# A change to a kernel

A Trainium2 kernel in raw Bass. Each change is traced through the code before it is run; then its result is given, and at the end why.

## The inputs

From the reference program:

~~~python
kernel_name = 'mk_adj_resnorm_d2_adj_r2_5c8205'
~~~

The reference program's inputs, by name, type and shape:

~~~text
x: float32 [2048, 256]
adj: int32 [2048, 2048]
nodemask: int32 [2048]
L0_gnn_h_target: float32 [2048, 256]
L0_gnn_ln1_scale: float32 [256]
L0_gnn_ln1_bias: float32 [256]
L0_gnn_Wq: float32 [256, 256]
L0_gnn_bq: float32 [256]
L0_gnn_Wk: float32 [256, 256]
L0_gnn_bk: float32 [256]
L0_gnn_Wv: float32 [256, 256]
L0_gnn_bv: float32 [256]
L0_gnn_Wo: float32 [256, 256]
L0_gnn_bo: float32 [256]
L0_gnn_ln2_scale: float32 [256]
L0_gnn_ln2_bias: float32 [256]
L0_gnn_W1: float32 [256, 1024]
L0_gnn_W2: float32 [1024, 256]
L1_gnn_W_w: float32 [256, 256]
L1_gnn_W_b: float32 [256]
L1_gnn_a: float32 [64, 1]
~~~

## The kernel

This version passes the check below. Parts that the changes do not touch are left out, as marked.

~~~python
import concourse.bass as bass
from concourse import mybir
from contextlib import ExitStack
P = 128
N = 2048
D = 256
H = 8
HD = D // H
NT = N // P
NC = D // P
FF = 4 * D
NF = FF // P
VW = HD + 1
PAIRS = NT // 2
NU = NT * NT
NV = NU + 6
NS = 2 * H
EPS = 1e-5
NEG = -1e30
EMPTY = -1e29
SLOPE = 0.2
# ... lines 22 to 28 stand in the diff
        def sb(name, shape, dt=f32):
            return ctx.enter_context(nc.sbuf_tensor(name, shape, dt))
        def pb(name, shape):
            return ctx.enter_context(nc.psum_tensor(name, shape, f32))
        def sem(name):
            return ctx.enter_context(nc.semaphore(name))
        xs = sb("xs", [P, NT, D])
        ht = sb("ht", [P, NT, D])
        krows = sb("krows", [P, NT, D])
        vrows = sb("vrows", [P, NT, H * VW])
        qT = sb("qT", [P, NT, NC, P])
        macc = sb("macc", [P, NT, H])
        vmean = sb("vmean", [P, D])
        k_dram = [nc.dram_tensor(f"k_dram{l}", (N, D), f32).ap() for l in range(2)]
        v_dram = [nc.dram_tensor(f"v_dram{l}", (N, H * VW), f32).ap() for l in range(2)]
# ... lines 44 to 59 left out
        s1c = sb("s1c", [P, NC])
        b1c = sb("b1c", [P, NC])
        bqc = sb("bqc", [P, NC])
        bhc = sb("bhc", [P, NC])
        nmi = sb("nmi", [P, NT], i32)
        tm = sb("tm", [P, NT])
        identf = sb("identf", [P, P])
        identb = sb("identb", [P, P], bf16)
        negi = sb("negi", [P, 4, P], bf16)
        onesm = sb("onesm", [P, P])
# ... lines 70 to 78 stand in the diff
        mrow = sb("mrow", [P, NU + 1], i32)
        invalid = sb("invalid", [P, NU + 1])
        tile4 = sb("tile4", [1, NU // 2 + 1, 4], i32)
        col4 = sb("col4", [1, NU // 2, 4], i32)
# ... lines 83 to 99 stand in the diff
        incl = sb("incl", [P, NT])
        tmp16 = sb("tmp16", [P, 2, NT])
        inclq = sb("inclq", [P, 3])
        t3 = sb("t3", [1, 1])
        xn = [sb(f"xn{r}", [P, 2, D]) for r in range(2)]
        hT = [sb(f"hT{r}", [P, 2, NC, P]) for r in range(2)]
        bhm = sb("bhm", [P, NC, P])
        ctx, group = ExitStack(), ctx
# ... lines 108 to 116 stand in the diff
        t0 = sb("t0", [1, NV])
        t1 = sb("t1", [1, NV])
        t2 = sb("t2", [1, NV])
        ctx.close()
# ... lines 121 to 123 left out
        Oacc = sb("Oacc", [P, NT, H * VW])
        ctx = ExitStack()
        urow = [sb(f"urow{r}", [P, 2], i32) for r in range(2)]
        vrow = [sb(f"vrow{r}", [P, 1], i32) for r in range(2)]
        uinv = [sb(f"uinv{r}", [P, 1]) for r in range(2)]
        Kg = [sb(f"Kg{r}", [P, D]) for r in range(2)]
        Vg = [sb(f"Vg{r}", [P, H * VW]) for r in range(2)]
        Mg = [sb(f"Mg{r}", [P, P], i32) for r in range(2)]
        Mb = [sb(f"Mb{r}", [P, P], bf16) for r in range(2)]
        qz = [sb(f"qz{r}", [P, H, P]) for r in range(2)]
        KTs = [sb(f"KTs{r}", [P, D]) for r in range(2)]
        Z = [sb(f"Z{r}", [P, H * P]) for r in range(2)]
        Y = sb("Y", [P, H * P])
        Pr = [sb(f"Pr{r}", [P, H * P]) for r in range(2)]
        PTs = [sb(f"PTs{r}", [P, H * P]) for r in range(2)]
        mu = sb("mu", [P, H])
        old = [sb(f"old{r}", [P, H]) for r in range(2)]
        dm = [sb(f"dm{r}", [P, H]) for r in range(2)]
        ea = [sb(f"ea{r}", [P, H]) for r in range(2)]
        ctx.close()
        ctx = ExitStack()
# ... lines 145 to 152 stand in the diff
        y = sb("y", [P, 2, D])
        yx = sb("yx", [P, 2, D])
        ctxT = sb("ctxT", [P, 2, NC, P])
        yT = sb("yT", [P, NC, 2, P])
# ... lines 157 to 162 left out
        pS = [pb(f"pS{r}", [P, H * P]) for r in range(2)]
        pPT = pb("pPT", [P, H * P])
        pKT = pb("pKT", [P, 512])
        pO = pb("pO", [P, 512])
        ld_x, ld_h, ld_w, ld_small = sem("ld_x"), sem("ld_h"), sem("ld_w"), sem("ld_small")
        ld_late = sem("ld_late")
        adj_ld = [sem(f"adj_ld{r}") for r in range(AR)]
        adj_used, consts, dconsts, waug = sem("adj_used"), sem("consts"), sem("dconsts"), sem("waug")
        ve_ready, rstd_ready = sem("ve_ready"), sem("rstd_ready")
        xn_ready, xn_used, ht_done = sem("xn_ready"), sem("xn_used"), sem("ht_done")
        tx_ready, hT_ready, hT_used = sem("tx_ready"), sem("hT_ready"), sem("hT_used")
        kvp_ready, kv_done = sem("kvp_ready"), sem("kv_done")
        qp_ready, q_done = sem("qp_ready"), sem("q_done")
        kv_stored = [sem("kv_stored0"), sem("kv_stored1")]
        any_ready, pos_ready, pay_ready = sem("any_ready"), sem("pos_ready"), sem("pay_ready")
        oh_ready, oh_used, idx_ready = sem("oh_ready"), sem("oh_used"), sem("idx_ready")
        done_ready, rows_ready = sem("done_ready"), sem("rows_ready")
# ... lines 180 to 183 left out
        S = []
        for l in range(2):
            S.append({n: sem(f"{n}_{l}") for n in (
                "k_got0", "k_got1", "v_got0", "v_got1", "m_got0", "m_got1", "q_got0", "q_got1",
                "listed", "vlisted", "mask_ready", "kt_ready", "kt_done", "s_ready", "s_free",
                "y_ready", "z_ready", "exp_done", "ea_done", "pt_ready", "pt_done",
                "pv_done", "merged", "q_clear")})
        M = [{n: sem(f"{n}_m{l}") for n in (
            "w8_ready", "ctx_ready", "ctxT_ready", "ctxT_done", "wo_ready", "ve_ready",
            "rstd_ready", "y_ready", "yT_ready", "yT_done", "h1_ready", "h1_done", "ff_ready",
# ... lines 194 to 199 left out
        def load4(engine, table, p, top):
            return nc.values_load_multi_w_load_instructions(
                table[0:1, ds(p, 1), :].rearrange("o p f -> o (p f)"), engines=[engine], min_val=0,
                max_val=top)[1]
        def wait_alone(e, semaphore, value):
            e.wait_ge(semaphore, value)
            e.sem_inc(carrier, 1)
        def heads(ap, w):
            return ap.rearrange("p (h w) -> p h w", w=w)
        def values(ap):
            return heads(ap, VW)[:, :, 0:HD]
        def store_rows(g, l, j, n):
            g.dma_start(k_dram[l].rearrange("(p a) w -> p a w", a=NT)[:, ds(j, n), :],
                        krows[:, ds(j, n), :]).then_inc(kv_stored[l], 16)
            g.dma_start(v_dram[l].rearrange("(p a) w -> p a w", a=NT)[:, ds(j, n), :],
                        vrows[:, ds(j, n), :]).then_inc(kv_stored[l], 16)
        def mean_part(j):
            return qT[:, ds(j, 1), :, :].rearrange("p o c t -> p (o c t)")
        SMALL = 16 * 15
        def sync_attention(sp, l):
            s = S[l]
            np_ = sp.value_load(npair[0:1, 0:1], min_val=1, max_val=NU // 2)
            def bring(u, r, j):
                sp.wait_ge(s["s_ready"], u + 1)
                for a in range(4):
                    rows = slice(HD * a, HD * a + HD)
                    sp.dma_start(qz[r][rows, a:H:4, :],
                                 qT[rows, ds(j, 1), :, :].rearrange("p o c t -> p (o c) t")
                                 ).then_inc(s[f"q_got{r}"], 16)
            sp.wait_ge(s["q_clear"], 1)
            tiles = load4(mybir.EngineType.SP, tile4, 0, NT - 1)
            bring(0, 0, tiles[2])
            bring(1, 1, tiles[3])
            with sp.Fori(0, np_) as p:
                tiles = load4(mybir.EngineType.SP, tile4, p + 1, NT - 1)
                bring(p * 2 + 2, 0, tiles[2])
                bring(p * 2 + 3, 1, tiles[3])
# ... lines 237 to 239 left out
        def _(sp):
            sp.dma_start(xs[:, :, :], x.rearrange("(p a) d -> p a d", a=NT)).then_inc(ld_x, 16)
            sp.dma_start(ht[:, :, :], h_target.rearrange("(p a) d -> p a d", a=NT)).then_inc(ld_h, 16)
# ... lines 243 to 245 left out
            with sp.Fori(1, NT // AR) as it:
                for r in range(AR):
                    sp.wait_ge(adj_used, it * AR + (r + 1 - AR))
                    sp.dma_start(adjb[r][:, :], adj_v[:, ds(it * AR + r, 1), :].rearrange(
# ... lines 250 to 253 left out
            with sp.Fori(0, PAIRS) as i:
# ... lines 255 to 260 left out
            with sp.Fori(0, PAIRS) as i:
# ... lines 262 to 265 left out
        def pool_attention(g, l):
            s = S[l]
            np_ = g.value_load(npair[0:1, 0:1], min_val=1, max_val=NU // 2)
            def sources(u, r, c):
                wait_alone(g, s["mask_ready"], u + 1)
                wait_alone(g, s["kt_ready"], u + 1)
                g.tensor_copy(urow[r][:, 0:1], srow[:, ds(c, 1)])
                g.tensor_copy(uinv[r][:, :], invalid[:, ds(c, 1)])
                g.tensor_copy(urow[r][:, 1:2], mrow[:, ds(c, 1)]).then_inc(s["listed"], 1)
                wait_alone(g, s["listed"], u + 1)
                g.indirect_dma_start(Mg[r][:, :], None, adj_s,
                                     bass.IndirectOffsetOnAxis(ap=urow[r][:, 1:2], axis=0)
                                     ).then_inc(s[f"m_got{r}"], 16)
                g.indirect_dma_start(Kg[r][:, :], None, k_dram[l],
                                     bass.IndirectOffsetOnAxis(ap=urow[r][:, 0:1], axis=0)
                                     ).then_inc(s[f"k_got{r}"], 16)
            def gather_values(r):
                g.indirect_dma_start(Vg[r][:, :], None, v_dram[l],
                                     bass.IndirectOffsetOnAxis(ap=vrow[r][:, 0:1], axis=0)
                                     ).then_inc(s[f"v_got{r}"], 16)
            def source_values(u, r, c):
                wait_alone(g, s["pv_done"], u + 1)
# ... lines 288 to 304 stand in the diff
            sources(3, 1, third)
            with g.Fori(0, np_) as p:
                columns = load4(mybir.EngineType.Pool, col4, p, NU)
                sources(p * 2 + 4, 0, columns[2])
                source_values(p * 2 + 1, 1, columns[0])
                sources(p * 2 + 5, 1, columns[3])
                source_values(p * 2 + 2, 0, columns[1])
# ... lines 312 to 317 left out
        def _(g):
            g.memset(identf[:, :], 0.0)
            g.memset(before[:, :], 1.0)
            g.memset(onesm[:, :], 1.0 / N)
# ... lines 322 to 337 stand in the diff
                            base=0, pattern=[[-1, P]], channel_multiplier=1)
# ... lines 339 to 346 stand in the diff
            g.drain()
            with g.Fori(0, NT // AR) as it:
                for k in range(AR):
                    j = it * AR + k
                    row = ht[:, ds(j, 1), :].rearrange("p o d -> p (o d)")
                    g.wait_ge(xn_ready, j + 1)
                    g.tensor_tensor(row, xn[k % 2][:, 1, :], s1bc[:, :], ALU.mult)
                    g.drain().then_inc(ht_done, 1)
                    g.tensor_tensor(row, row, bobc[:, :], ALU.add)
                wait_alone(g, kv_done, it * AR + (AR + 2))
                store_rows(g, 0, it * AR, AR)
# ... lines 358 to 362 left out
            def average(i):
                for k in range(2):
                    mine = Oacc[:, ds(i * 2 + k, 1), :].rearrange("p o w -> p (o w)")
                    g.tensor_tensor(heads(ctxr[:, k, :], HD), values(mine),
                                    w8[:, ds(i * 2 + k, 1), :].rearrange("p o h -> p (o h)")
                                    .unsqueeze(2).broadcast_to([P, H, HD]), ALU.mult)
                    g.tensor_tensor(heads(tmpr[:, k, :], HD), heads(vmean[:, :], HD),
                                    e8[:, ds(i * 2 + k, 1), :].rearrange("p o h -> p (o h)")
                                    .unsqueeze(2).broadcast_to([P, H, HD]), ALU.mult)
                g.drain()
                g.tensor_tensor(ctxr[:, :, :], ctxr[:, :, :], tmpr[:, :, :], ALU.add
                                ).then_inc(m["ctx_ready"], 1)
            def rsqrt(count):
                g.wait_ge(m["ve_ready"], count)
                g.tensor_tensor(rstd[:, 0:2], ve[:, 0:2], nhalf[:, 0:2], ALU.pow
                                ).then_inc(m["rstd_ready"], 1)
            def residual(i):
                g.wait_ge(m["y_ready"], i + 1)
                g.tensor_tensor(yx[:, :, :], y[:, :, :], xs[:, ds(i * 2, 2), :], ALU.add
# ... lines 382 to 388 left out
            g.memset(qrow[:, :, 1:D:HD], 1.0)
# ... lines 390 to 392 left out
            g.memset(krows[:, :, 0:D:HD], 1.0).then_inc(consts, 1)
            residual(0)
            rsqrt(2)
            with g.Fori(1, PAIRS - 1) as i:
# ... lines 397 to 408 left out
            with g.Fori(0, PAIRS) as i:
                for k in range(2):
                    last = g.tensor_tensor(heads(mean_part(i * 2 + k), HD), heads(vmean[:, :], HD),
# ... lines 412 to 414 left out
            with g.Fori(0, PAIRS) as i:
                pair = ds(i * 2, 2)
                wait_alone(g, m["ve_ready"], i + 1)
                g.tensor_tensor(rstd[:, pair], ve[:, pair], nhalf[:, 0:2], ALU.pow)
                g.drain()
                g.tensor_tensor(shift[:, pair], negmean[:, pair], rstd[:, pair], ALU.mult
                                ).then_inc(m["rstd_ready"], 1)
        def bcast(ap):
            return ap.partition_broadcast(P)
        def act_attention(act, l):
# ... lines 425 to 431 left out
            def keys(u, r):
                act.wait_ge(s["kt_ready"], u + 3)
                act.wait_ge(s["s_ready"], u + 1)
                act.activation(KTs[r][:, :], pKT[:, 0:D], ACT.Copy).then_inc(s["kt_done"], 1)
            def slope(u, r):
                act.wait_ge(s["s_ready"], u + 3)
                act.wait_ge(s["s_free"], u + 2)
                act.activation(Y[:, :], pS[r][:, :], ACT.Copy, scale=SLOPE).then_inc(s["y_ready"], 1)
            def weights(u, r):
                act.wait_ge(s["z_ready"], u + 3)
# ... lines 442 to 444 left out
            def transposed(u, r):
                act.wait_ge(s["pt_ready"], u + 3)
                act.wait_ge(s["pv_done"], u + 1)
                act.activation(PTs[r][:, :], pPT[:, :], ACT.Copy).then_inc(s["pt_done"], 1)
# ... lines 449 to 454 left out
            with act.Fori(0, np_) as p:
# ... lines 456 to 463 left out
        def _(act):
            def small(dst, src):
                act.dma_start(dst, src).then_inc(ld_small, 16)
            for c in range(NC):
                rows = slice(P * c, P * c + P)
# ... lines 469 to 471 left out
            small(s1c[:, :], ln1_sc)
            small(b1c[:, :], ln1_bc)
            small(bqc[:, :], bqc_d)
# ... lines 475 to 481 left out
            for q in range(4):
                small(acol[HD * q:HD * (q + 1), :], att_a)
# ... lines 484 to 488 left out
            act.dma_start(wwT[:, :, 0:D], WwT.rearrange("(c p) n -> p c n", p=P)).then_inc(ld_late, 16)
            act.dma_start(s2bc[:, :], bcast(ln2_s)).then_inc(ld_late, 16)
            act.dma_start(b2bc[:, :], bcast(ln2_b)).then_inc(ld_late, 16)
# ... lines 492 to 520 stand in the diff
            m = M[0]
            act.preload_act_table(ACT.Gelu_apprx_tanh)
            def turned(i, src, dst, ready, done):
                act.wait_ge(m[ready], i + 1)
                act.activation(dst, src, ACT.Copy).then_inc(m[done], 1)
            def turned_ctx(i):
                turned(i, pS[0][:, 0:512], ctxT[:, :, :, :].rearrange("p k c t -> p (k c t)"),
                       "ctxT_ready", "ctxT_done")
            def turned_y(i):
                turned(i, pS[1][:, 0:512], yT[:, :, :, :].rearrange("p c k t -> p (c k t)"),
                       "yT_ready", "yT_done")
            def turned_x1(i):
                act.wait_ge(m["x1_ready"], i + 1)
                act.activation(xs[:, ds(i * 2, 2), :], x1s[:, :, :], ACT.Copy)
                turned(i, pKT[:, :], x1T[:, :, :, :].rearrange("p k c t -> p (k c t)"),
                       "x1T_ready", "x1T_done")
            def turned_q(i):
                turned(i, pKT[:, :], qT[:, ds(i * 2, 2), :, :].rearrange("p k c t -> p (k c t)"),
                       "qrT_ready", "qT_done")
            def gelu(i):
                for f in range(NF // 2):
                    act.wait_ge(m["h1_ready"], i * (NF // 2) + (f + 1))
                    act.activation(h1[:, 2 * f:2 * f + 2, :].rearrange("p f t -> p (f t)"),
                                   (pS[1][:, 512:1024], pPT[:, 0:512])[f % 2],
# ... lines 545 to 551 left out
            with act.Fori(1, PAIRS - 1) as i:
# ... lines 553 to 566 left out
            def exponentials(i):
                e = vrows[:, ds(i * 2, 2), 0:D]
                wait_alone(act, m["c_ready"], i + 1)
                act.activation(e, krows[:, ds(i * 2, 2), :], ACT.Relu, scale=-1.0
                               ).then_inc(m["relu_done"], 1)
                wait_alone(act, m["relu_done"], i + 1)
                act.activation(e, e, ACT.Exp, scale=-1.0).then_inc(m["exp_ready"], 1)
            def normalised(i):
                wait_alone(act, m["rstd_ready"], i + 1)
                for k in range(2):
                    j = i * 2 + k
                    last = act.activation(krows[:, ds(j, 1), :], ht[:, ds(j, 1), :], ACT.Identity,
                                          bias=shift[:, ds(j, 1)], scale=rstd[:, ds(j, 1)])
                last.then_inc(m["out_ready"], 1)
            exponentials(0)
            with act.Fori(0, PAIRS - 1) as i:
                exponentials(i + 1)
                normalised(i)
            normalised(PAIRS - 1)
# ... lines 586 to 599 stand in the diff
                v.wait_ge(s[f"m_got{r}"], half * 16 + 16)
                v.wait_ge(s["s_ready"], u + 1)
                v.tensor_scalar(Mb[r][:, :], Mg[r][:, :], 0.0, uinv[r][:, 0:1], ALU.is_equal, ALU.max
                                ).then_inc(s["mask_ready"], 1)
            def leak(u, r):
                v.wait_ge(s["y_ready"], u + 1)
                v.wait_ge(s["exp_done"], u + 1)
                v.tensor_tensor(Z[r][:, :], pS[r][:, :], Y[:, :], ALU.max).then_inc(s["s_free"], 1)
            def add(u, j):
                mine = per_tile(Oacc, j)
                v.wait_ge(s["pv_done"], u + 3)
                v.tensor_tensor(mine, mine, pO[:, 0:H * VW], ALU.add).then_inc(s["merged"], 1)
            def rescale(u, r, j):
                mine = per_tile(Oacc, j)
                v.wait_ge(s["ea_done"], u + 2)
                v.tensor_tensor(heads(mine, VW), heads(mine, VW),
                                ea[r][:, :].unsqueeze(2).broadcast_to([P, H, VW]), ALU.mult)
            def step(u, r, tiles):
                scores = Z[r] if l else pS[r]
                v.wait_ge(s["s_free" if l else "s_ready"], u + 3)
                v.tensor_reduce(mu[:, :], heads(scores[:, :], P), AX.X, ALU.max)
                kept = per_tile(macc, tiles[2])
# ... lines 622 to 624 left out
                rescale(u - 2, r, tiles[0])
                v.drain()
                v.wait_ge(s["exp_done"], u + 1)
                v.tensor_tensor(dm[r][:, :], old[r][:, :], kept, ALU.subtract)
                v.tensor_tensor(heads(Z[r][:, :], P), heads(scores[:, :], P),
                                kept.unsqueeze(2).broadcast_to([P, H, P]), ALU.subtract
                                ).then_inc(s["z_ready"], 1)
                add(u - 2, tiles[0])
# ... lines 633 to 638 left out
            with v.Fori(0, np_) as p:
                tiles = load4(mybir.EngineType.DVE, tile4, p, NT - 1)
                for r in range(2):
                    mask(p * 2 + (r + 2), r, p + 1)
                    step(p * 2 + r, r, tiles[r:r + 3])
            tiles = load4(mybir.EngineType.DVE, tile4, np_, NT - 1)
            for r in range(2):
                v.drain()
                rescale(np_ * 2 + (r - 2), r, tiles[r])
                v.drain()
                add(np_ * 2 + (r - 2), tiles[r])
        def averaging_weights(v, ready):
            sums = Oacc[:, :, :].rearrange("p j (h w) -> p j h w", w=VW)[:, :, :, HD]
            v.tensor_scalar(e8[:, :, :], macc[:, :, :], EMPTY, None, ALU.is_lt)
            v.drain()
            v.tensor_tensor(l8[:, :, :], e8[:, :, :], sums, ALU.add)
            v.tensor_scalar(w8[:, :, :], e8[:, :, :], -1.0, 1.0, ALU.mult, ALU.add)
# ... lines 656 to 658 left out
            v.tensor_tensor(w8[:, :, :], w8[:, :, :], l8[:, :, :], ALU.mult).then_inc(ready, 1)
        def statistics(v, rows, ready):
            v.drain()
            for k in range(2):
                v.bn_stats(stats[:, k, :], rows[:, k, :])
# ... lines 664 to 667 left out
            v.tensor_scalar(ve[:, 0:2], mv[:, 0:2, 1], EPS, None, ALU.add).then_inc(ready, 1)
        def between(v):
            m = M[0]
            def norm2(i, count):
# ... lines 672 to 675 left out
                v.wait_ge(m["rstd_ready"], count)
# ... lines 677 to 688 left out
            def norm3(i, count):
# ... lines 690 to 694 left out
                v.wait_ge(m["rstd_ready"], count)
# ... lines 696 to 714 left out
            v.wait_ge(consts, 2)
# ... lines 716 to 724 left out
            v.tensor_copy(vmean[:, :], pS[0][:, 0:D])
        def ending(v):
            m = M[1]
            def average(i):
                for k in range(2):
                    j = ds(i * 2 + k, 1)
                    v.tensor_tensor(heads(krows[:, j, :].rearrange("p o d -> p (o d)"), HD),
                                    values(Oacc[:, j, :].rearrange("p o w -> p (o w)")),
                                    w8[:, j, :].rearrange("p o h -> p (o h)").unsqueeze(2)
                                    .broadcast_to([P, H, HD]), ALU.mult)
            def fill(i):
                pair = krows[:, ds(i * 2, 2), :].rearrange("p k d -> p (k d)")
                v.wait_ge(m["mean_ready"], i + 1)
                v.tensor_tensor(pair, pair, qT[:, ds(i * 2, 2), :, :].rearrange("p k c t -> p (k c t)"),
                                ALU.add).then_inc(m["c_ready"], 1)
            def positive(i):
                v.scalar_tensor_tensor(ht[:, ds(i * 2, 2), :], krows[:, ds(i * 2, 2), :], 0.0,
                                       xs[:, ds(i * 2, 2), :], ALU.max, ALU.add)
            def negative(i):
                v.wait_ge(m["exp_ready"], i + 1)
                v.scalar_tensor_tensor(ht[:, ds(i * 2, 2), :], vrows[:, ds(i * 2, 2), 0:D], -1.0,
                                       ht[:, ds(i * 2, 2), :], ALU.add, ALU.add)
            def moments(i):
                for k in range(2):
                    v.bn_stats(stats[:, k, :], ht[:, ds(i * 2 + k, 1), :].rearrange("p o d -> p (o d)"))
            def gather_moments():
                for k in range(2):
                    v.bn_aggr(mv[:, k, :], stats[:, k, :])
            def hand_over(i):
                v.tensor_scalar(negmean[:, ds(i * 2, 2)], mv[:, 0:2, 0], -1.0, None, ALU.mult)
                v.tensor_scalar(ve[:, ds(i * 2, 2)], mv[:, 0:2, 1], EPS, None, ALU.add
                                ).then_inc(m["ve_ready"], 1)
# ... lines 757 to 764 left out
            with v.Fori(0, PAIRS - 1) as i:
# ... lines 766 to 777 left out
            moments(PAIRS - 1)
            v.drain()
            gather_moments()
            v.drain()
# ... lines 782 to 801 stand in the diff
            v.wait_ge(consts, 1)
            v.tensor_copy(identb[:, :], identf[:, :])
            v.tensor_scalar(negi[:, :, :], identf[:, :].unsqueeze(1).broadcast_to([P, 4, P]), NEG,
                            None, ALU.mult)
            for c in range(NC):
                for q in range(4):
                    rows = slice(HD * q, HD * q + HD)
                    for i in range(2):
                        h = i * H + 4 * c + q
                        v.tensor_copy(ablk[rows, c, h:h + 1], acol[rows, i:i + 1])
# ... lines 812 to 828 stand in the diff
                                    adjb[k][:, :].rearrange("p (j a) -> p j a", a=P), AX.X, ALU.max,
                                    apply_absolute_value=True).then_inc(adj_used, 1)
                def keys_values(j, r):
                    v.wait_ge(kvp_ready, j + 1)
                    kvp = pPT[:, 512 * r:512 * r + 512]
                    v.scalar_tensor_tensor(krows[:, ds(j, 1), :].rearrange("p o d -> p (o d)"),
                                           kvp[:, 0:D], tm[:, ds(j, 1)], bkv[:, 0:D],
                                           ALU.mult, ALU.add)
                    v.scalar_tensor_tensor(values(vrows[:, ds(j, 1), :].rearrange("p o d -> p (o d)")),
                                           heads(kvp[:, D:2 * D], HD), tm[:, ds(j, 1)],
                                           heads(bkv[:, D:2 * D], HD),
                                           ALU.mult, ALU.add).then_inc(kv_done, 1)
# ... lines 841 to 853 stand in the diff
            v.drain()
            v.tensor_scalar(placei[:, :], place[:, :], float(P - 1), None, ALU.add)
            v.drain()
            v.tensor_scalar(loi[:, :], placei[:, :], P - 1, None, ALU.bitwise_and)
            v.tensor_scalar(placei[:, :], placei[:, :], 7, None, ALU.logical_shift_right)
            v.drain()
# ... lines 860 to 894 stand in the diff
            v.tensor_scalar(nbf[:, :], pS[1][:, 512:512 + NT], float(P - 1), None, ALU.add)
            v.drain()
            v.tensor_copy(nbi[:, :], nbf[:, :])
# ... lines 898 to 903 left out
            v.tensor_tensor_scan(incl[:, :], tmp16[:, 0, :], nbf[:, :], 0.0, ALU.mult, ALU.add)
            v.drain()
            v.tensor_tensor(tmp16[:, 0, :], incl[:, :], identf[:, 0:NT], ALU.mult)
            v.tensor_tensor(tmp16[:, 1, :], nbf[:, :], identf[:, 0:NT], ALU.mult)
            v.drain()
            v.tensor_reduce(inclq[:, 0:2], tmp16[:, :, :], AX.X, ALU.add)
            v.memset(inclq[:, 2:3], 1.0)
            v.drain()
            v.tensor_scalar(done[:, :], iou[0:NT, :], inclq[0:NT, 0:1], None, ALU.is_ge
                            ).then_inc(done_ready, 1)
            v.wait_ge(rows_ready, 1)
            tile_of, units_before = pKT[0:1, 0:NV], pO[0:1, 0:NV]
            v.scalar_tensor_tensor(t0[:, :], tile_of, float(NT), iou[0:1, :], ALU.mult, ALU.add)
            v.tensor_scalar(t1[:, :], iou[0:1, :], incl[0:1, NT - 1:NT], None, ALU.is_lt)
            v.tensor_scalar(t2[:, :], tile_of, float(NT - 1), None, ALU.min)
            v.drain()
            v.scalar_tensor_tensor(t0[:, :], t0[:, :], 1.0, units_before, ALU.add, ALU.subtract)
            v.memset(utile[:, 0:2], 0)
            v.tensor_copy(utile[:, 2:], t2[:, :])
            v.tensor_scalar(t3[:, :], incl[0:1, NT - 1:NT], 1.0, None, ALU.add)
            v.drain()
            v.tensor_tensor(ucol[:, :], t0[:, :], t1[:, :], ALU.mult)
            v.tensor_copy(npair[:, 1:2], t3[:, :])
            v.drain()
            v.tensor_copy(tile4[:, :, 0:2], utile[:, 0:NU + 2].rearrange("o (p f) -> o p f", f=2))
            v.tensor_copy(tile4[:, :, 2:4], utile[:, 2:NU + 4].rearrange("o (p f) -> o p f", f=2))
            v.tensor_copy(npair[:, 3:4], ucol[:, 0:1])
            v.tensor_copy(col4[:, :, 0:2], ucol[:, 1:NU + 1].rearrange("o (p f) -> o p f", f=2))
            v.tensor_copy(col4[:, :, 2:4], ucol[:, 4:NU + 4].rearrange("o (p f) -> o p f", f=2))
            v.tensor_scalar(npair[:, 2:3], npair[:, 1:2], 1, None, ALU.logical_shift_right)
            v.drain()
            v.tensor_scalar(npair[:, 0:1], npair[:, 2:3], 1.0, None, ALU.max)
            v.tensor_copy(npair[:, 1:2], ucol[:, 3:4])
            v.wait_ge(waug, 1)
            for c in range(NC):
                v.tensor_copy(wwT[:, c, D:D + NS], pPT[:, 512 + NS * c:512 + NS * (c + 1)])
            v.tensor_copy(bh[:, D:D + NS], pPT[:, 512 + 2 * NS:512 + 3 * NS])
            v.wait_ge(vm_ready, 1)
            v.tensor_copy(vmean[:, :], pS[0][:, 0:D])
# ... lines 943 to 950 left out
        def mean_values(pe):
            for j in range(NT):
                last = pe.matmul(heads(pS[0][:, 0:D], HD), onesm[:, :], values(vrows[:, j, :]),
                                 start=(j == 0), stop=(j == NT - 1))
            last.then_inc(vm_ready, 1)
        def tensor_attention(pe, l):
            s = S[l]
            np_ = pe.value_load(npair[0:1, 0:1], min_val=1, max_val=NU // 2)
# ... lines 959 to 969 left out
            def scores(u, r, half):
                pe.wait_ge(s["mask_ready"], u + 3)
                pe.wait_ge(s["s_free" if l else "z_ready"], u + 1)
# ... lines 973 to 1011 left out
        def dense(pe):
# ... lines 1013 to 1067 left out
            pe.wait_ge(m["ve_ready"], 1)
# ... lines 1069 to 1073 left out
            with pe.Fori(1, PAIRS - 1) as i:
# ... lines 1075 to 1090 left out
        def _(pe):
            pe.drain().then_inc(xn_used, 2)
            pe.drain().then_inc(hT_used, 2)
            pe.wait_ge(consts, 1)
            pe.wait_ge(ld_w, 16 * 6)
            with pe.Fori(0, NT // 2) as it:
                def turn(j, r):
                    pe.wait_ge(xn_ready, j + 1)
                    pe.wait_ge(hT_ready, j + 1)
                    for i in range(2):
                        for c in range(NC):
                            last = pe.transpose(pS[r][:, (2 * i + c) * P:(2 * i + c + 1) * P],
                                                xn[r][:, i, c * P:(c + 1) * P], identf[:, :])
                    last.then_inc(tx_ready, 1)
                    pe.drain().then_inc(xn_used, 1)
                def project(j, r):
                    pe.wait_ge(hT_ready, j + 3)
                    pe.wait_ge(kv_done, j + 1)
                    for c in range(NC):
                        last = pe.matmul(pPT[:, 512 * r:512 * r + 512], hT[r][:, 0, c, :],
                                         wkv[:, c, :], start=(c == 0), stop=(c == NC - 1))
                    last.then_inc(kvp_ready, 1)
                    pe.wait_ge(q_done, j + 1)
                    for f in range(NC):
                        for c in range(NC):
                            last = pe.matmul((pKT, pO)[r][:, f * P:(f + 1) * P],
                                             wq[:, c, f * P:(f + 1) * P], hT[r][:, 1, c, :],
                                             start=(c == 0), stop=(c == NC - 1))
                    last.then_inc(qp_ready, 1)
                    pe.drain().then_inc(hT_used, 1)
                for r in range(2):
                    turn(it * 2 + r, r)
                for r in range(2):
                    project(it * 2 + r, r)
            pe.wait_ge(any_ready, 1)
            pe.wait_ge(hT_ready, NT + 2)
            pe.wait_ge(q_done, NT + 2)
            pe.wait_ge(kv_done, NT + 2)
            pe.matmul(pS[0][:, 512:512 + NU], before[:, :], any16[:, :], start=True, stop=False,
                      skip_group_check=True)
            for i in range(NT - 1):
                mine = any16[:, NT * i:NT * (i + 1)]
                last = pe.matmul(pS[0][:, 512 + NT * (i + 1):512 + NU].rearrange("p (n j) -> p n j", j=NT),
                                 ones16[:, :], mine.unsqueeze(1).broadcast_to([P, NT - 1 - i, NT]),
                                 start=False, stop=(i == NT - 2), skip_group_check=True)
            for i in range(NT):
# ... lines 1137 to 1158 stand in the diff
                    pe.matmul(pPT[:, 512 + NS * c:512 + NS * (c + 1)], ww[:, o, c * P:(c + 1) * P],
                              ablk[:, o, :], start=(o == 0), stop=(o == NC - 1))
            for o in range(NC):
                last = pe.matmul(pPT[:, 512 + 2 * NS:512 + 3 * NS], bhm[:, o, :], ablk[:, o, :],
# ... lines 1163 to 1168 stand in the diff
            dense(pe)
            meet(pe, 3)
            tensor_attention(pe, 1)
            meet(pe, 4)
def kernel(x, adj, nodemask, L0_gnn_h_target, L0_gnn_ln1_scale, L0_gnn_ln1_bias, L0_gnn_Wq,
# ... lines 1174 to 1183 left out
    host = dict(x=x, h_target=L0_gnn_h_target, adj_s=adj_s, nodemask=nodemask,
# ... lines 1185 to 1190 left out
                att_a=by_chunk(L1_gnn_a, HD))
# ... lines 1192 to 1195 left out
    args["out"] = nc.dram_tensor("out_0", (N, D), mybir.dt.float32, kind="ExternalOutput").ap()
# ... lines 1197 to 1199 left out
~~~

## The check

Each version is built for the chip and then run in the instruction-level simulator with its race detector on. The run must end, and the outputs must be finite and agree with the reference within bounds. A version can fail by a data race, a semaphore race, a deadlock, NaN or inf, wrong values, a read of memory that it has not written, or a refusal by the build. The simulator fills memory that was never written with NaN and refuses most reads of bytes that still belong to an earlier tile. The race detector takes semaphore waits and drains, with what follows from them, as order. Queue order serves between TensorE's matmuls and transposes, except in the row-tile case below; on another engine it does not order a compute instruction's write after an earlier compute instruction's read, whatever the distance. It also counts as data races, when nothing orders them, two engines on one PSUM bank and 32-partition quadrant, reads included; two matmuls from different row tiles of one tiling mode into one bank and quadrant; and two Pool instructions in which different Q7 cores both read or both write the same 16 partitions, the cores being counted from each operand's start partition. A wait on an engine's compute instruction covers its earlier compute instructions. Most reads of SBUF or PSUM bytes last written under another tensor's name are refused, padding included.

## Change 1, to the kernel above

~~~diff
--- before.py
+++ after.py
@@ -22,7 +22,8 @@
 AR = 4
 def build(nc, ln1_sc, ln1_bc, bqc_d, Wbc, x, h_target, adj_s, nodemask, ln1_s, ln1_b, Wq, Wk, bk, Wv, bv, Wo, bo,
           ln2_s, ln2_b, W1, W2, Ww, WwT, Wb, att_a, out):
-    f32, bf16, i32 = mybir.dt.float32, mybir.dt.bfloat16, mybir.dt.int32
+    f32, i32 = mybir.dt.float32, mybir.dt.int32
+    bf16, f16 = mybir.dt.bfloat16, mybir.dt.float16
     ALU, ACT, AX = mybir.AluOpType, mybir.ActivationFunctionType, mybir.AxisListType
     ds = bass.ds
     with ExitStack() as ctx:
@@ -70,9 +71,7 @@
         ones16 = sb("ones16", [P, P], bf16)
         before = sb("before", [P, P], bf16)
         nhalf = sb("nhalf", [P, 2 * NT])
-        pvals = sb("pvals", [P, 1])
-        ioc = sb("ioc", [P, P], bf16)
-        iob = sb("iob", [P, NT], bf16)
+        ioc = sb("ioc", [P, P], f16)
         ioh = sb("ioh", [P, NU], bf16)
         iou = sb("iou", [P, NV])
         srow = sb("srow", [P, NU + 1], i32)
@@ -83,17 +82,19 @@
         npair = sb("npair", [1, 4], i32)
         stats = sb("stats", [P, 4, 6])
         mv = sb("mv", [P, 2 * NT, 2])
-        mv4 = sb("mv4", [P, 4, 2])
         ve = sb("ve", [P, 2 * NT])
         rstd = sb("rstd", [P, 2 * NT])
+        negmean = sb("negmean", [P, 2 * NT])
+        shift = sb("shift", [P, 2 * NT])
         ctx, whole = ExitStack(), ctx
+        xstats = sb("xstats", [P, 2 * NT, 6])
         anyf = sb("anyf", [P, NU])
         any16 = sb("any16", [P, NU], bf16)
         place = sb("place", [P, NU])
         placei = sb("placei", [P, NU], i32)
         loi = sb("loi", [P, NU], i32)
         lof = sb("lof", [P, NU])
-        hif = sb("hif", [P, NU], bf16)
+        hif = sb("hif", [P, NU])
         srcf = sb("srcf", [P, NU])
         nbi = sb("nbi", [P, NT], i32)
         nbf = sb("nbf", [P, NT])
@@ -108,9 +109,11 @@
         adjb = [sb(f"adjb{r}", [P, N], i32) for r in range(AR)]
         ctx.close()
         ctx = ExitStack()
-        pay = sb("pay", [P, NU, 2, NT], bf16)
-        oneh = [sb(f"oneh{r}", [P, NT, P], bf16) for r in range(2)]
-        ab = sb("ab", [P, NT, 2, NT])
+        pay = sb("pay", [P, NU, NT], f16)
+        oneh = [sb(f"oneh{r}", [P, NT, P], f16) for r in range(2)]
+        slots = [sb(f"slots{r}", [P, NT]) for r in range(2)]
+        node1 = sb("node1", [P, NU])
+        idp1 = sb("idp1", [P, NU])
         ucol = sb("ucol", [1, NV], i32)
         utile = sb("utile", [1, NV + 2], i32)
         done = sb("done", [NT, NV])
@@ -145,8 +148,6 @@
         e8 = sb("e8", [P, NT, H])
         w8 = sb("w8", [P, NT, H])
         l8 = sb("l8", [P, NT, H])
-        negmean = sb("negmean", [P, NT])
-        shift = sb("shift", [P, NT])
         ctxr = sb("ctxr", [P, 2, D])
         tmpr = sb("tmpr", [P, 2, D])
         z = sb("z", [P, 2, D])
@@ -288,17 +289,14 @@
                 g.tensor_copy(vrow[r][:, 0:1], srow[:, ds(c, 1)]).then_inc(s["vlisted"], 1)
                 wait_alone(g, s["vlisted"], u + 2)
                 gather_values(r)
-            for r in range(2):
-                last = g.memset(qz[r][:, :, :], 0.0)
-            last.then_inc(s["q_clear"], 1)
+            first = g.value_load(npair[0:1, 3:4], min_val=0, max_val=NU)
+            sources(0, 0, first)
+            columns = load4(mybir.EngineType.Pool, col4, 0, NU)
+            sources(1, 1, columns[0])
             g.memset(PTs[1][:, :], 0.0)
             g.memset(vrow[1][:, :], 0).then_inc(s["vlisted"], 1)
             wait_alone(g, s["vlisted"], 1)
             gather_values(1)
-            first = g.value_load(npair[0:1, 3:4], min_val=0, max_val=NU)
-            sources(0, 0, first)
-            columns = load4(mybir.EngineType.Pool, col4, 0, NU)
-            sources(1, 1, columns[0])
             source_values(0, 0, first)
             sources(2, 0, columns[1])
             third = g.value_load(npair[0:1, 1:2], min_val=0, max_val=NU)
@@ -322,16 +320,11 @@
             g.memset(ones16[:, :], 1.0)
             g.memset(nhalf[:, :], -0.5)
             g.memset(ablk[:, :, :], 0.0)
-            g.memset(vrows[:, :, :], 1.0)
             g.iota(ioc[:, :], [[1, P]], base=0, channel_multiplier=0,
-                   allow_small_or_imprecise_dtypes=True)
-            g.iota(iob[:, :], [[1, NT]], base=1, channel_multiplier=0,
                    allow_small_or_imprecise_dtypes=True)
             g.iota(ioh[:, :], [[1, NT], [0, NT]], base=0, channel_multiplier=0,
                    allow_small_or_imprecise_dtypes=True)
             g.iota(iou[:, :], [[1, NV]], base=0, channel_multiplier=0,
-                   allow_small_or_imprecise_dtypes=True)
-            g.iota(pvals[:, :], [[0, 1]], base=1, channel_multiplier=1,
                    allow_small_or_imprecise_dtypes=True)
             g.drain()
             g.affine_select(out=identf[:, :], in_=identf[:, :], compare_op=ALU.not_equal, fill=1.0,
@@ -339,8 +332,16 @@
             g.affine_select(out=before[:, :], in_=before[:, :], compare_op=ALU.is_ge, fill=0.0,
                             base=-1, pattern=[[1, P]], channel_multiplier=-1)
             g.drain().then_inc(consts, 1)
-            g.wait_ge(ve_ready, 1)
-            g.tensor_tensor(rstd[:, :], ve[:, :], nhalf[:, :], ALU.pow).then_inc(rstd_ready, 1)
+            for i in range(2):
+                mine = slice(NT * i, NT * (i + 1))
+                g.wait_ge(ve_ready, i + 1)
+                g.tensor_tensor(rstd[:, mine], ve[:, mine], nhalf[:, 0:NT], ALU.pow)
+                g.drain()
+                g.tensor_tensor(shift[:, mine], negmean[:, mine], rstd[:, mine], ALU.mult
+                                ).then_inc(rstd_ready, 1)
+            g.memset(vrows[:, :, HD:H * VW:VW], 1.0)
+            g.iota(idp1[:, :], [[1, NT], [0, NT]], base=1, channel_multiplier=NT,
+                   allow_small_or_imprecise_dtypes=True).then_inc(consts, 1)
             g.wait_ge(ld_small, SMALL)
             g.drain().then_inc(ht_done, 2)
             g.tensor_tensor(bobc[:, :], bobc[:, :], b1bc[:, :], ALU.add)
@@ -492,29 +493,46 @@
             act.drain().then_inc(hT_ready, 2)
             act.drain().then_inc(q_done, 2)
             act.preload_act_table(ACT.Identity)
-            act.wait_ge(dconsts, 1)
-            with act.Fori(0, NT // 2) as it:
-                def scale(j, r):
-                    act.wait_ge(tx_ready, j + 1)
-                    act.wait_ge(hT_used, j + 1)
-                    for i in range(2):
-                        for c in range(NC):
-                            last = act.activation(
-                                hT[r][:, i, c, :], pS[r][:, (2 * i + c) * P:(2 * i + c + 1) * P],
-                                ACT.Identity, bias=b1c[:, c:c + 1], scale=s1c[:, c:c + 1])
-                    last.then_inc(hT_ready, 1)
-                def queries(j, r):
-                    act.wait_ge(qp_ready, j + 1)
+            def normalise(j, r):
+                wait_alone(act, xn_used, j + 1)
+                wait_alone(act, ht_done, j + 1)
+                for i, src in enumerate((xs, ht)):
+                    last = act.activation(xn[r][:, i, :], src[:, ds(j, 1), :].rearrange("p o d -> p (o d)"),
+                                          ACT.Identity, bias=shift[:, ds(j + i * NT, 1)],
+                                          scale=rstd[:, ds(j + i * NT, 1)])
+                last.then_inc(xn_ready, 1)
+            def scale(j, r):
+                act.wait_ge(tx_ready, j + 1)
+                act.wait_ge(hT_used, j + 1)
+                for i in range(2):
                     for c in range(NC):
                         last = act.activation(
-                            qT[:, ds(j, 1), c, :].rearrange("p o t -> p (o t)"),
-                            (pKT, pO)[r][:, c * P:(c + 1) * P],
-                            ACT.Identity, bias=bqc[:, c:c + 1], scale=float(HD) ** -0.5)
-                    last.then_inc(q_done, 1)
+                            hT[r][:, i, c, :], pS[r][:, (2 * i + c) * P:(2 * i + c + 1) * P],
+                            ACT.Identity, bias=b1c[:, c:c + 1], scale=s1c[:, c:c + 1])
+                last.then_inc(hT_ready, 1)
+            def queries(j, r):
+                act.wait_ge(qp_ready, j + 1)
+                for c in range(NC):
+                    last = act.activation(
+                        qT[:, ds(j, 1), c, :].rearrange("p o t -> p (o t)"),
+                        (pKT, pO)[r][:, c * P:(c + 1) * P],
+                        ACT.Identity, bias=bqc[:, c:c + 1], scale=float(HD) ** -0.5)
+                last.then_inc(q_done, 1)
+            act.wait_ge(rstd_ready, 2)
+            for r in range(2):
+                normalise(r, r)
+            act.wait_ge(ld_small, SMALL)
+            act.wait_ge(dconsts, 1)
+            with act.Fori(0, NT // 2 - 1) as it:
                 for r in range(2):
                     scale(it * 2 + r, r)
+                    normalise(it * 2 + (r + 2), r)
                 for r in range(2):
                     queries(it * 2 + r, r)
+            for r in range(2):
+                scale(NT - 2 + r, r)
+            for r in range(2):
+                queries(NT - 2 + r, r)
             meet(act, 1)
             act_attention(act, 0)
             meet(act, 2)
@@ -586,14 +604,18 @@
         def vector_attention(v, l):
             s = S[l]
             np_ = v.value_load(npair[0:1, 0:1], min_val=1, max_val=NU // 2)
+            v.drain().then_inc(s["mask_ready"], 2)
+            v.drain().then_inc(s["s_free"], 2)
+            v.drain().then_inc(s["z_ready"], 2)
+            for r in range(2):
+                last = v.memset(qz[r][:, :, :], 0.0)
+            last.then_inc(s["q_clear"], 1)
             v.memset(macc[:, :, :], NEG)
             v.memset(Oacc[:, :, :], 0.0)
             for r in range(2):
                 v.memset(ea[r][:, :], 1.0)
             v.memset(pO[:, 0:H * VW], 0.0)
-            v.drain().then_inc(s["mask_ready"], 2)
-            v.drain().then_inc(s["s_free"], 2)
-            v.drain().then_inc(s["z_ready"], 2)
+            v.drain()
             def per_tile(a, j):
                 return a[:, ds(j, 1), :].rearrange("p o w -> p (o w)")
             def mask(u, r, half):
@@ -782,20 +804,17 @@
             hand_over(PAIRS - 1)
         @block.vector
         def _(v):
-            v.wait_ge(ld_x, 16)
-            v.wait_ge(ld_h, 16)
-            with v.Fori(0, NT // 2) as it:
-                for k in range(2):
-                    for i, src in enumerate((xs, ht)):
-                        v.bn_stats(stats[:, 2 * k + i, :],
-                                   src[:, ds(it * 2 + k, 1), :].rearrange("p o d -> p (o d)"))
+            for i, (src, loaded) in enumerate(((xs, ld_x), (ht, ld_h))):
+                v.wait_ge(loaded, 16)
+                for j in range(NT):
+                    v.bn_stats(xstats[:, NT * i + j, :], src[:, j, :])
                 v.drain()
-                for k in range(4):
-                    v.bn_aggr(mv4[:, k, :], stats[:, k, :])
+                for j in range(NT):
+                    v.bn_aggr(mv[:, NT * i + j, :], xstats[:, NT * i + j, :])
                 v.drain()
-                v.tensor_copy(mv[:, ds(it * 4, 4), :], mv4[:, :, :])
-            v.drain()
-            v.tensor_scalar(ve[:, :], mv[:, :, 1], EPS, None, ALU.add).then_inc(ve_ready, 1)
+                mine = slice(NT * i, NT * (i + 1))
+                v.tensor_scalar(negmean[:, mine], mv[:, mine, 0], -1.0, None, ALU.mult)
+                v.tensor_scalar(ve[:, mine], mv[:, mine, 1], EPS, None, ALU.add).then_inc(ve_ready, 1)
             v.wait_ge(ld_small, SMALL)
             v.tensor_scalar(tm[:, :], nmi[:, :], 1.0, None, ALU.is_equal)
             v.tensor_scalar(bqc[:, :], bqc[:, :], float(HD) ** -0.5, None, ALU.mult)
@@ -812,17 +831,7 @@
             v.tensor_copy(bhm[:, :, :], bhc[:, :].unsqueeze(2).broadcast_to([P, NC, P]))
             v.drain().then_inc(dconsts, 1)
             v.drain().then_inc(kv_done, 2)
-            v.wait_ge(rstd_ready, 1)
             with v.Fori(0, NT // AR) as it:
-                def normalise(j, r):
-                    v.wait_ge(xn_used, j + 1)
-                    v.wait_ge(ht_done, j + 1)
-                    for i, src in enumerate((xs, ht)):
-                        last = v.tensor_scalar(
-                            xn[r][:, i, :], src[:, ds(j, 1), :].rearrange("p o d -> p (o d)"),
-                            mv[:, ds(j * 2 + i, 1), 0:1].rearrange("p o d -> p (o d)"),
-                            rstd[:, ds(j * 2 + i, 1)], ALU.subtract, ALU.mult)
-                    last.then_inc(xn_ready, 1)
                 def edges(j, k):
                     v.wait_ge(adj_ld[k], it * 16 + 16)
                     v.tensor_reduce(anyf[:, ds(j * NT, NT)],
@@ -841,13 +850,12 @@
                 for half in range(AR // 2):
                     pair = [(it * AR + (2 * half + r), r) for r in range(2)]
                     for j, r in pair:
-                        normalise(j, r)
-                    for j, r in pair:
                         edges(j, 2 * half + r)
                     for j, r in pair:
                         keys_values(j, r)
             v.drain()
             v.tensor_scalar(any16[:, :], anyf[:, :], 0.0, None, ALU.is_gt).then_inc(any_ready, 1)
+            v.wait_ge(consts, 2)
             v.wait_ge(pos_ready, 1)
             v.scalar_tensor_tensor(place[:, :], pS[0][:, 512:512 + NU], 1.0, any16[:, :],
                                    ALU.add, ALU.mult)
@@ -860,35 +868,28 @@
             v.tensor_copy(lof[:, :], loi[:, :])
             v.tensor_copy(hif[:, :], placei[:, :])
             v.drain()
-            v.tensor_tensor(pay[:, :, 1, :], hif[:, :].unsqueeze(2).broadcast_to([P, NU, NT]),
-                            iob[:, :].unsqueeze(1).broadcast_to([P, NU, NT]), ALU.is_equal)
-            v.drain()
-            v.tensor_scalar(pay[:, :, 0, :], pay[:, :, 1, :], pvals[:, 0:1], None, ALU.mult)
-            v.drain()
-            v.tensor_tensor(pay[:, :, 1, :], pay[:, :, 1, :],
-                            ioh[:, :].unsqueeze(2).broadcast_to([P, NU, NT]), ALU.mult)
-            v.drain().then_inc(pay_ready, 1)
+            for b in range(NT):
+                last = v.scalar_tensor_tensor(pay[:, :, b], hif[:, :], float(b + 1), idp1[:, :],
+                                              ALU.is_equal, ALU.mult)
+            last.then_inc(pay_ready, 1)
             with v.Fori(0, NT // 2) as it:
                 for r in range(2):
-                    j = it * 2 + r
-                    v.wait_ge(oh_used, j + 1)
+                    v.tensor_copy(slots[r][:, :], lof[:, ds(it * 2 + r, NT, step=NT)])
+                v.drain()
+                for r in range(2):
+                    v.wait_ge(oh_used, it * 2 + (r + 1))
                     for i in range(NT):
-                        last = v.tensor_scalar(oneh[r][:, i, :], ioc[:, :], lof[:, ds(j + i * NT, 1)],
+                        last = v.tensor_scalar(oneh[r][:, i, :], ioc[:, :], slots[r][:, i:i + 1],
                                                None, ALU.is_equal)
                     last.then_inc(oh_ready, 1)
             v.wait_ge(idx_ready, 1)
-            v.tensor_copy(ab[:, :, :, :].rearrange("p j w b -> p (j w b)"), pPT[:, 0:512])
+            v.tensor_copy(node1[:, :], pPT[:, 0:NU])
             v.memset(srow[:, 0:1], 0)
             v.memset(mrow[:, 0:1], 0)
             v.memset(invalid[:, 0:1], 1.0)
             v.drain()
-            tiles = srcf[:, :].rearrange("p (j b) -> p j b", b=NT)
-            v.scalar_tensor_tensor(tiles, ab[:, :, 0, :], float(NT), ab[:, :, 1, :],
-                                   ALU.mult, ALU.add)
-            v.tensor_scalar(invalid[:, 1:].rearrange("p (j b) -> p j b", b=NT), ab[:, :, 0, :], 0.0,
-                            None, ALU.is_equal)
-            v.drain()
-            v.tensor_scalar(srcf[:, :], srcf[:, :], float(-NT), 0.0, ALU.add, ALU.max)
+            v.tensor_scalar(invalid[:, 1:], node1[:, :], 0.0, None, ALU.is_equal)
+            v.tensor_scalar(srcf[:, :], node1[:, :], -1.0, 0.0, ALU.add, ALU.max)
             v.drain()
             v.tensor_copy(srow[:, 1:], srcf[:, :])
             v.scalar_tensor_tensor(mrow[:, 1:], srcf[:, :], float(NT), ioh[:, :], ALU.mult, ALU.add)
@@ -1137,22 +1138,6 @@
                 last = pe.matmul(pS[1][:, 512:512 + NT], ones16[:, :], any16[:, NT * i:NT * (i + 1)],
                                  start=(i == 0), stop=(i == NT - 1))
             last.then_inc(pos_ready, 1)
-            pe.drain().then_inc(oh_used, 2)
-            pe.wait_ge(pay_ready, 1)
-            with pe.Fori(0, NT // 2) as it:
-                for r in range(2):
-                    j = it * 2 + r
-                    pe.wait_ge(oh_ready, j + 1)
-                    for i in range(NT):
-                        last = pe.matmul(pPT[:, ds(j * 2 * NT, 2 * NT)], oneh[r][:, i, :],
-                                         pay[:, ds(j + i * NT, 1), :, :].rearrange("p o w b -> p (o w b)"),
-                                         start=(i == 0), stop=(i == NT - 1))
-                    pe.drain().then_inc(oh_used, 1)
-            pe.drain().then_inc(idx_ready, 1)
-            pe.wait_ge(done_ready, 1)
-            pe.matmul(pKT[0:1, 0:NV], inclq[0:NT, 2:3], done[:, :], start=True, stop=True)
-            pe.matmul(pO[0:1, 0:NV], inclq[0:NT, 1:2], done[:, :], start=True, stop=True
-                      ).then_inc(rows_ready, 1)
             pe.wait_ge(ld_late, 16 * 7)
             for c in range(NC):
                 for o in range(NC):
@@ -1163,6 +1148,22 @@
                                  start=(o == 0), stop=(o == NC - 1))
             last.then_inc(waug, 1)
             mean_values(pe)
+            pe.drain().then_inc(oh_used, 2)
+            pe.wait_ge(pay_ready, 1)
+            with pe.Fori(0, NT // 2) as it:
+                for r in range(2):
+                    j = it * 2 + r
+                    pe.wait_ge(oh_ready, j + 1)
+                    for i in range(NT):
+                        last = pe.matmul(pPT[:, ds(j * NT, NT)], oneh[r][:, i, :],
+                                         pay[:, ds(j + i * NT, 1), :].rearrange("p o b -> p (o b)"),
+                                         start=(i == 0), stop=(i == NT - 1))
+                    pe.drain().then_inc(oh_used, 1)
+            pe.drain().then_inc(idx_ready, 1)
+            pe.wait_ge(done_ready, 1)
+            pe.matmul(pKT[0:1, 0:NV], inclq[0:NT, 2:3], done[:, :], start=True, stop=True)
+            pe.matmul(pO[0:1, 0:NV], inclq[0:NT, 1:2], done[:, :], start=True, stop=True
+                      ).then_inc(rows_ready, 1)
             meet(pe, 1)
             tensor_attention(pe, 0)
             meet(pe, 2)
~~~

### Trace

Step 1, the diff in order.
- Types: adds `f16`. Constants: `pvals` and `iob` go, and `ioc` becomes f16.
- `mv4` goes, `negmean`/`shift` become long-lived `[P, 2*NT]`, `xstats` is new, and `hif` becomes f32.
- After the `ctx.close()` that follows `adjb`: `pay` becomes `[P,NU,NT]` f16 and `oneh` f16; `slots`, `node1` and `idp1` are new; `ab` goes.
- Pool attention: the `qz` memsets leave, and `sources(0)`/`sources(1)` move ahead of the `PTs[1]` and `vrow[1]` memsets.
- Pool start: the whole-`vrows` memset goes. `rstd`/`shift` are made in two halves. A strided `vrows` memset and `iota(idp1)` follow, with a second `consts` increment.
- ACT takes over `normalise` and peels its loop.
- DVE attention: the initial increments move ahead of the memsets, and `qz` is cleared there.
- DVE start: unrolled statistics, `normalise` gone, `v.wait_ge(consts, 2)` added, payload rewritten, `node1` decoded from `pPT[:, 0:NU]`.
- PE: the `waug` products and `mean_values` move ahead of the one-hot loop, whose output is now 16 columns per tile.

Step 2, statistics. `xstats` is written by `bn_stats` for j = 0..15 per source, drained, aggregated to `mv[NT*i+j]` and drained again; then `negmean` and `ve` are written. `ve_ready` reaches 1 and then 2. Pool waits for `i + 1`, computes `rstd`, drains, and computes `shift`; `rstd_ready` reaches 2. The wait on the `ve` increment also covers the earlier `negmean` write on DVE. ACT's `wait_ge(rstd_ready, 2)` covers both halves. The value is x*rstd + (-mean*rstd), as intended.

Step 3, does the ACT pipeline block? `xn_used` and `ht_done` both start at 2. `normalise(0)` and `normalise(1)` need 1 and 2. In the loop, trip 0 runs `scale(0)`, then `normalise(2)`, which needs `xn_used` 3; PE's `turn(0)` gives that after reading `xn[0]`. The last trip, it=6, normalises 14 and 15, and the peeled part scales 14 and 15. Pool's row work for j needs `xn_ready` j+1, which ACT gives after reading `ht` row j. The second Pool add on row j has no drain before a later `ht_done`, but `normalise(j+2)` reads row j+2, which Pool has not yet changed. No cycle appears.

Step 4, `vrows`. The slice `HD:H*VW:VW` names 32, 65, ..., 263, eight columns per tile. DVE writes `values(...)`, columns 0..31 of each head. The bytes are disjoint and together complete. Pool's `g.drain().then_inc(ht_done, 2)` stands between this memset and `store_rows`.

Step 5, where does `idp1` live? `sb` enters its tensor in the current `ctx`. The code reads `ctx, group = ExitStack(), ctx`, then `adjb = [sb(f"adjb{r}", [P, N], i32) for r in range(AR)]`, then `ctx.close()`, then a new `ExitStack()` in which `pay`, `oneh`, `slots`, `node1`, `idp1` are taken. The new names therefore receive the bytes that `adjb` released. In bytes per partition from that base:
- `adjb[0]` 0..8191, `adjb[1]` 8192..16383, `adjb[2]` 16384..24575, `adjb[3]` 24576..32767;
- `pay` 256*16*2 = 8192, so 0..8191;
- `oneh` 2 * 16*128*2 = 8192, so 8192..16383;
- `slots` 2 * 64 = 128, so 16384..16511;
- `node1` 1024, so 16512..17535;
- `idp1` 1024, so 17536..18559.
`idp1` lies inside `adjb[2]`; small padding does not take it out of the 32 KiB.

Step 6, when is `idp1` written? Pool issues `g.iota(idp1[:, :], ...).then_inc(consts, 1)` right after the second `rstd_ready` increment. The waits before it on Pool are `ve_ready` 1 and 2. DVE gives those after waiting for `ld_x` and `ld_h` only, before its first `edges` call. No printed wait on that path names `adj_ld` or `adj_used`.

Step 7, who uses `adjb[2]` then? The adjacency loads signal `adj_ld[k]`. The first AR loads stand in lines left out, ahead of `with sp.Fori(1, NT // AR)`; the loop loads are printed and write `adjb[r][:, :]` for trips 1..3 after `adj_used >= it*AR + r - 3`. DVE's `edges(j, 2)` reads `adjb[2]` at j = 2, 6, 10, 14 after its `adj_ld`. For j = 6 SP waits on `adj_used` 3 and writes all 8192 bytes, the `idp1` range included. SP's wait on DVE's increment follows `ve_ready` but does not follow the Pool iota. The iota and the DMA write are unordered, and so are the iota and the DVE reduce. The SBUF page of the Trainium skill gives DMA and engine accesses separate ports, so contention does not serialise them either.

Step 8, could `consts` close it? DVE's `v.wait_ge(consts, 2)` comes after all `edges` calls, so it orders only the later payload read. By then the later adjacency loads may have replaced `idp1`. The overlap is a fault on every schedule, as the two accesses lack an order whichever lands first.

Step 9, the other `consts` wait. `between` still has `v.wait_ge(consts, 2)`, formerly met by Pool's `krows` memset and now met by the iota. `norm3` waits for `rstd_ready` too, and Pool issues `rsqrt(2)` after that memset. The `krows` uses on DVE are left out, so this stays a weak point, not a finding.

Step 10, one-hot product. Positions 0..127 and ids up to 2048 are exact in f16: 11 significant bits hold 2048. `ds(it*2 + r, NT, step=NT)` picks column j + 16i, matching the old index. The `slots` rewrite follows DVE's own `oneh` reads of it without a drain between trips, except that DVE's `wait_ge(oh_used, ...)` waits on PE. For trip 1's copies, the previous trip's `slots[1]` readers have no printed wait before the overwrite. That is a second possible write-after-read race, met later.

Step 11, PE reorder. `waug` uses `pPT` bank 1 and `mean_values` uses `pS[0]` bank 0, after `hT_ready`, `q_done` and `kv_done` at NT+2. DVE meanwhile reads `pS[0][:, 512:]`, which is another bank. This holds.

Step 12, attention start. `sources(0)` and `sources(1)` need `mask_ready` 1 and 2, given by DVE's drain. PE's `scores(0)` needs `mask_ready` 3, from `mask(0)`, which follows the `pO` memset on DVE. SP waits for `q_clear`. Nothing fails here on printed lines.

Step 13, weighing. The `idp1` iota over the live `adjb[2]` comes first in time and holds on every schedule. The `slots` rewrite is later. A refused read under the other name, or wrong ids, would be the follow-on of the same overlap, but the unordered write is the first thing the detector can meet. The forecast is a data race.

Verdict before the run: it fails with a data race (chance of passing: 4 in 100).

### Result

The version failed with a data race.

~~~text
RaceCondition: Single-core race (core 0)
WRITE(idp1) without proper synchronization with prior op WRITE(adjb2) that updates adj_ld2 to 16, but this WRITE only waited on adj_ld2 >= 0. The prior op is SDMA packets on HWDGE queue of SP (qSPDynamicHW) engines 0,1,2,3,4,5,6,7,8,9,10,11,12,13,14,15 (#4 on engine 0).
Prior Instruction I-56 :  SP DMACopy out=[dt.int32@adjb2_set:[[2048, 128], [1, 2048]]] in=[dt.int32@in_adj_s_set+4096:[[32768, 128], [1, 2048]]] queue=qSPDynamicHW mode=Copy oob_is_err=True cce_op=AluOpType.bypass single_packet=False ant_dge_precooked=True  update:S[adj_ld2]+=16
Current Instruction I-642 :  PL Iota out=[dt.float32@idp1_set:[[256, 128], [1, 256]]] pattern=[[1, 16], [0, 16]] base=1 channel_multiplier=16  update:S[consts]++1
~~~

## Trying a fix

Steps 5 to 7 found it: WRITE(idp1), I-642, shares bytes with adjb2, filled by I-56 under adj_ld2 16. idp1 needs bytes outside adjb and an early consts 1. That also restores krows as consts 2, step 9; step 10's slots rewrite needs a drain.

~~~diff
--- before.py
+++ after.py
@@ -89,4 +89,5 @@
         ctx, whole = ExitStack(), ctx
         xstats = sb("xstats", [P, 2 * NT, 6])
+        idp1 = sb("idp1", [P, NU])
         anyf = sb("anyf", [P, NU])
         any16 = sb("any16", [P, NU], bf16)
@@ -114,5 +115,4 @@
         slots = [sb(f"slots{r}", [P, NT]) for r in range(2)]
         node1 = sb("node1", [P, NU])
-        idp1 = sb("idp1", [P, NU])
         ucol = sb("ucol", [1, NV], i32)
         utile = sb("utile", [1, NV + 2], i32)
@@ -325,4 +325,6 @@
             g.iota(ioh[:, :], [[1, NT], [0, NT]], base=0, channel_multiplier=0,
                    allow_small_or_imprecise_dtypes=True)
+            g.iota(idp1[:, :], [[1, NT], [0, NT]], base=1, channel_multiplier=NT,
+                   allow_small_or_imprecise_dtypes=True)
             g.iota(iou[:, :], [[1, NV]], base=0, channel_multiplier=0,
                    allow_small_or_imprecise_dtypes=True)
@@ -341,6 +343,4 @@
                                 ).then_inc(rstd_ready, 1)
             g.memset(vrows[:, :, HD:H * VW:VW], 1.0)
-            g.iota(idp1[:, :], [[1, NT], [0, NT]], base=1, channel_multiplier=NT,
-                   allow_small_or_imprecise_dtypes=True).then_inc(consts, 1)
             g.wait_ge(ld_small, SMALL)
             g.drain().then_inc(ht_done, 2)
@@ -856,5 +856,4 @@
             v.drain()
             v.tensor_scalar(any16[:, :], anyf[:, :], 0.0, None, ALU.is_gt).then_inc(any_ready, 1)
-            v.wait_ge(consts, 2)
             v.wait_ge(pos_ready, 1)
             v.scalar_tensor_tensor(place[:, :], pS[0][:, 512:512 + NU], 1.0, any16[:, :],
@@ -874,4 +873,5 @@
             last.then_inc(pay_ready, 1)
             with v.Fori(0, NT // 2) as it:
+                v.drain()
                 for r in range(2):
                     v.tensor_copy(slots[r][:, :], lof[:, ds(it * 2 + r, NT, step=NT)])
~~~

idp1 now lies beside xstats, so no adjacency load touches it, and DVE's wait for consts 1 covers its iota. The wait for consts 2 in between again counts the krows memset. The new drain orders the slots reads before their rewrite. The group grows by 1024 bytes per partition, which likely fits. The main risk is a fault in left-out attention lines that the first race hid, such as the moved memsets. Chance of passing: 72 in 100.

The patched version passed the check.

The pass confirms the patch in the simulator; it was not run on a chip. It cures the overlap by giving `idp1` bytes of its own. "and an early consts 1" is not a need: once apart, DVE's `v.wait_ge(consts, 2)` already orders the late iota. The patch gives up the iota's late place, and the new drain keeps `slots` copies from overlapping the previous trip's `oneh` writes. No run tested the drain or the `consts` edits alone.

## Why change 1 failed

The rule is the checker's: two accesses to the same bytes by two engines, or by an engine and a DMA, of which at least one is a write, need an order from waits or drains, directly or through a chain of them. Closing an `ExitStack` releases bytes but makes no engine wait.

Before the change, the small constants stood ahead of `adjb`, and every tensor of the scope opened after `adjb` was closed was first written by DVE after its `edges` calls.

A second rule decides `slots`: outside TensorE, queue order does not order a compute instruction's write after an earlier compute instruction's read.

A chip would be harmed, by the code itself (not run). If the iota lands after the first load, `edges` reads its values as adjacency. Whichever lands first, the loads of tiles 6, 10 and 14 overwrite `idp1` before the payload reads it.

The trace in hindsight. The forecast of a data race was right. Steps 5 and 6 decided it: the byte layout and Pool's waits.

Step 7 is false in "The iota and the DMA write are unordered, and so are the iota and the DVE reduce", said of tile 6. `edges(2)` follows `keys_values(0)`, which needs PE, ACT's `normalise(0)` and `ht_done`; Pool's first `ht_done` drain follows the iota. For the same reason the sentence before it is false where it says that SP's wait "does not follow the Pool iota": `adj_used` 3 comes from `edges(2)`. Only the first load is unordered; its line is left out, but the message shows it as I-56.

Step 8's "may have replaced" is too weak: the loads for tiles 6, 10 and 14 always do.

Step 3's "has no drain before a later `ht_done`" is false: each later `ht_done` increment is on `g.drain()`.

Step 10's `slots` race follows from the printed lines and also covers `slots[0]`; no run showed it, and the patched version drains first. Step 12 rests on a left-out `mask` call. In the patched version the second `consts` increment is again the one on the `krows` memset, so step 9's doubt does not arise there.

To carry over. When a new tensor is written early, find which earlier-closed tensors' bytes its allocation scope reuses. Check that its accesses are ordered against every access to those tensors, DMA loads included, and that none of these refills the bytes between its write and its last read.
